# State-space stage: deeper ring of output staging buffers with one store semaphore per slot, and a shared block-diagonal spread helper

A Trainium2 kernel in raw Bass, reviewed for correctness before it was run.

## The reference

~~~python
import numpy as np
import jax
import jax.numpy as jnp
def _softmax(x, axis=-1):
    return jax.nn.softmax(x, axis=axis)
def _gelu(x):
    return jax.nn.gelu(x, approximate=True)
def _silu(x):
    return jax.nn.silu(x)
def _sigmoid(x):
    return jax.nn.sigmoid(x)
def _layernorm(x, axis=-1, eps=1e-05):
    m = jnp.mean(x, axis=axis, keepdims=True)
    v = jnp.var(x, axis=axis, keepdims=True)
    return (x - m) / jnp.sqrt(v + eps)
def _scatter_add(tgt, idx, src, axis=0):
    return tgt.at[idx].add(src)
def _segment_sum(src, seg, n):
    return jax.ops.segment_sum(src, seg, n)
kernel_name = 'mk_hybrid_d1_jaxref_r4_75da8e'
def setup_inputs(seed: int=0):
    np.random.seed(seed)
    _w = jnp.asarray
    def _L0_attn_a_setup():
        import jax, jax.numpy as jnp
        import numpy as np
        D_MODEL = 256
        N_HEAD = 16
        HEAD_DIM = D_MODEL // N_HEAD
        EPS = 1e-06
        B, T = (4, 256)
        def _eml(x, agg, eps=EPS):
            return jnp.log(jnp.abs(x) + eps) - jnp.log(agg + eps)
        def _split_heads(t):
            b, s, _ = t.shape
            return t.reshape(b, s, N_HEAD, HEAD_DIM).transpose(0, 2, 1, 3)
        key = jax.random.key(seed)
        k0, k1, k2, k3 = jax.random.split(key, 4)
        x = jax.random.normal(k0, (B, T, D_MODEL), dtype=jnp.float32)
        bound = 0.1 / np.sqrt(D_MODEL)
        w_qkv = jax.random.uniform(k1, (3 * D_MODEL, D_MODEL), jnp.float32, -bound, bound)
        w_ky = jax.random.uniform(k2, (D_MODEL, D_MODEL), jnp.float32, -bound, bound)
        w_proj = jax.random.uniform(k3, (D_MODEL, D_MODEL), jnp.float32, -bound, bound)
        return {'x': x, 'w_qkv': w_qkv, 'w_ky': w_ky, 'w_proj': w_proj}
    _L0_attn_a_in = _L0_attn_a_setup()
    def _L0_attn_b_setup():
        import jax, jax.numpy as jnp
        import numpy as np
        D_MODEL = 256
        EXP = 2
        D_IN = D_MODEL * EXP
        D_STATE = 16
        CONV_D = 4
        BATCH = 4
        SEQ = 512
        def _rmsnorm(x, w, eps=1e-06):
            return x * jax.lax.rsqrt(jnp.mean(x * x, axis=-1, keepdims=True) + eps) * w
        key = jax.random.key(seed)
        ks = jax.random.split(key, 8)
        sd = 1.0 / np.sqrt(D_MODEL)
        sdi = 1.0 / np.sqrt(D_IN)
        return {'x': jax.random.normal(ks[0], (BATCH, SEQ, D_MODEL), jnp.float32), 'norm_w': jnp.ones((D_MODEL,), jnp.float32), 'Win': jax.random.normal(ks[1], (D_MODEL, D_IN), jnp.float32) * sd, 'b_in': jnp.zeros((D_IN,), jnp.float32), 'conv_w': jax.random.normal(ks[2], (D_IN, 1, CONV_D), jnp.float32) * 0.5, 'conv_b': jnp.zeros((D_IN,), jnp.float32), 'A': jax.random.normal(ks[3], (D_IN, D_STATE, D_STATE), jnp.float32) * 0.1, 'Bm': jax.random.normal(ks[4], (D_IN, D_STATE, 1), jnp.float32), 'Cm': jax.random.normal(ks[5], (D_IN, 1, D_STATE), jnp.float32), 'Wout': jax.random.normal(ks[6], (D_IN, D_MODEL), jnp.float32) * sdi, 'b_out': jnp.zeros((D_MODEL,), jnp.float32)}
    _L0_attn_b_in = _L0_attn_b_setup()
    def _L0_ffn_setup():
        import jax, jax.numpy as jnp
        import numpy as np
        B, S, D, H, E = (8, 512, 256, 1024, 16)
        key = jax.random.key(seed)
        ks = jax.random.split(key, 4)
        sd = 1.0 / np.sqrt(D).astype(np.float32)
        sh = 1.0 / np.sqrt(H).astype(np.float32)
        return {'x': jax.random.normal(ks[0], (B, S, D), jnp.float32), 'Wg': jax.random.normal(ks[1], (D, E), jnp.float32) * sd, 'bg': jnp.zeros((E,), jnp.float32), 'W1': jax.random.normal(ks[2], (E, D, H), jnp.float32) * sd, 'b1': jnp.zeros((E, H), jnp.float32), 'W2': jax.random.normal(ks[3], (E, H, D), jnp.float32) * sh, 'b2': jnp.zeros((E, D), jnp.float32)}
    _L0_ffn_in = _L0_ffn_setup()
    _d = {'L0_attn_a_x': _L0_attn_a_in['x'], 'L0_attn_a_w_qkv': _L0_attn_a_in['w_qkv'], 'L0_attn_a_w_ky': _L0_attn_a_in['w_ky'], 'L0_attn_a_w_proj': _L0_attn_a_in['w_proj'], 'L0_attn_b_norm_w': _L0_attn_b_in['norm_w'], 'L0_attn_b_Win': _L0_attn_b_in['Win'], 'L0_attn_b_b_in': _L0_attn_b_in['b_in'], 'L0_attn_b_conv_w': _L0_attn_b_in['conv_w'], 'L0_attn_b_conv_b': _L0_attn_b_in['conv_b'], 'L0_attn_b_A': _L0_attn_b_in['A'], 'L0_attn_b_Bm': _L0_attn_b_in['Bm'], 'L0_attn_b_Cm': _L0_attn_b_in['Cm'], 'L0_attn_b_Wout': _L0_attn_b_in['Wout'], 'L0_attn_b_b_out': _L0_attn_b_in['b_out'], 'L0_ffn_Wg': _L0_ffn_in['Wg'], 'L0_ffn_bg': _L0_ffn_in['bg'], 'L0_ffn_W1': _L0_ffn_in['W1'], 'L0_ffn_b1': _L0_ffn_in['b1'], 'L0_ffn_W2': _L0_ffn_in['W2'], 'L0_ffn_b2': _L0_ffn_in['b2']}
    _x0 = _d['L0_attn_a_x']
    _d['L0_attn_a_x'] = jax.random.normal(jax.random.fold_in(jax.random.key(seed), 1), (16, 512, 256), dtype=_x0.dtype)
    del _x0
    return _d
def reference(L0_attn_a_x, L0_attn_a_w_qkv, L0_attn_a_w_ky, L0_attn_a_w_proj, L0_attn_b_norm_w, L0_attn_b_Win, L0_attn_b_b_in, L0_attn_b_conv_w, L0_attn_b_conv_b, L0_attn_b_A, L0_attn_b_Bm, L0_attn_b_Cm, L0_attn_b_Wout, L0_attn_b_b_out, L0_ffn_Wg, L0_ffn_bg, L0_ffn_W1, L0_ffn_b1, L0_ffn_W2, L0_ffn_b2):
    def _L0_attn_a_ref(x, w_qkv, w_ky, w_proj):
        import jax, jax.numpy as jnp
        import numpy as np
        D_MODEL = 256
        N_HEAD = 16
        HEAD_DIM = D_MODEL // N_HEAD
        EPS = 1e-06
        B, T = (4, 256)
        def _eml(x, agg, eps=EPS):
            return jnp.log(jnp.abs(x) + eps) - jnp.log(agg + eps)
        def _split_heads(t):
            b, s, _ = t.shape
            return t.reshape(b, s, N_HEAD, HEAD_DIM).transpose(0, 2, 1, 3)
        b, t, _ = x.shape
        qkv = x @ w_qkv.T
        q, k, v = jnp.split(qkv, 3, axis=-1)
        q, k, v = (_split_heads(q), _split_heads(k), _split_heads(v))
        scale = 1.0 / np.sqrt(HEAD_DIM)
        L = jnp.einsum('bhqd,bhkd->bhqk', q, k) * scale
        mask = jnp.tril(jnp.ones((t, t), dtype=L.dtype))[None, None]
        k_y = _split_heads(x @ w_ky.T)
        L_y = jnp.einsum('bhqd,bhkd->bhqk', q, k_y) * scale
        agg = jnp.sum(jnp.exp(jnp.clip(L_y, -15.0, 15.0)) * mask, axis=-1, keepdims=True) + EPS
        r = _eml(L, agg)
        w = jax.nn.softplus(r) * mask
        A = w / (jnp.sum(w, axis=-1, keepdims=True) + EPS)
        out = jnp.einsum('bhqk,bhkd->bhqd', A, v)
        out = out.transpose(0, 2, 1, 3).reshape(b, t, D_MODEL)
        return out @ w_proj.T
    def _L0_attn_b_ref(x, norm_w, Win, b_in, conv_w, conv_b, A, Bm, Cm, Wout, b_out):
        import jax, jax.numpy as jnp
        import numpy as np
        D_MODEL = 256
        EXP = 2
        D_IN = D_MODEL * EXP
        D_STATE = 16
        CONV_D = 4
        BATCH = 4
        SEQ = 512
        def _rmsnorm(x, w, eps=1e-06):
            return x * jax.lax.rsqrt(jnp.mean(x * x, axis=-1, keepdims=True) + eps) * w
        res = x
        h = _rmsnorm(x, norm_w)
        u = h @ Win + b_in
        u = u.transpose(0, 2, 1)
        u = jax.lax.conv_general_dilated(u, conv_w, window_strides=(1,), padding=[(CONV_D - 1, 0)], feature_group_count=D_IN, dimension_numbers=('NCH', 'OIH', 'NCH')) + conv_b[None, :, None]
        u = u.transpose(0, 2, 1)
        Bv = Bm[:, :, 0]
        Cv = Cm[:, 0, :]
        def step(hc, u_t):
            hc = jnp.einsum('bdr,drs->bds', hc, A) + u_t[:, :, None] * Bv[None]
            y = jnp.einsum('bds,ds->bd', hc, Cv)
            return (hc, y)
        h0 = jnp.zeros((x.shape[0], D_IN, D_STATE), u.dtype)
        _, ys = jax.lax.scan(step, h0, u.transpose(1, 0, 2))
        y = ys.transpose(1, 0, 2)
        return y @ Wout + b_out + res
    def _L0_ffn_ref(x, Wg, bg, W1, b1, W2, b2):
        import jax, jax.numpy as jnp
        import numpy as np
        B, S, D, H, E = (8, 512, 256, 1024, 16)
        d = x.shape[-1]
        xf = x.reshape(-1, d)
        n_tok = xf.shape[0]
        n_exp = Wg.shape[1]
        cap = -(-n_tok // n_exp)
        score = jax.nn.softmax(xf @ Wg + bg, axis=-1)
        gate = jnp.max(score, axis=-1)
        idx = jnp.argmax(score, axis=-1)
        onehot = jax.nn.one_hot(idx, n_exp, dtype=jnp.int32)
        pos = jnp.sum((jnp.cumsum(onehot, axis=0) - 1) * onehot, axis=-1)
        keep = pos < cap
        safe_pos = jnp.where(keep, pos, cap - 1)
        buf = jnp.zeros((n_exp, cap, d), x.dtype).at[idx, safe_pos].add(jnp.where(keep[:, None], xf, 0.0))
        h = jax.nn.relu(jnp.einsum('ecd,edh->ech', buf, W1) + b1[:, None, :])
        y = jnp.einsum('ech,ehd->ecd', h, W2) + b2[:, None, :]
        out = y[idx, safe_pos] * gate[:, None]
        out = jnp.where(keep[:, None], out, 0.0)
        return out.reshape(x.shape)
    x = L0_attn_a_x
    x = x + _L0_attn_a_ref(_layernorm(x, axis=-1), L0_attn_a_w_qkv, L0_attn_a_w_ky, L0_attn_a_w_proj)
    x = x + _L0_ffn_ref(_layernorm(x, axis=-1), L0_ffn_Wg, L0_ffn_bg, L0_ffn_W1, L0_ffn_b1, L0_ffn_W2, L0_ffn_b2)
    x = x + _L0_attn_b_ref(_layernorm(x, axis=-1), L0_attn_b_norm_w, L0_attn_b_Win, L0_attn_b_b_in, L0_attn_b_conv_w, L0_attn_b_conv_b, L0_attn_b_A, L0_attn_b_Bm, L0_attn_b_Cm, L0_attn_b_Wout, L0_attn_b_b_out)
    x = x + _L0_ffn_ref(_layernorm(x, axis=-1), L0_ffn_Wg, L0_ffn_bg, L0_ffn_W1, L0_ffn_b1, L0_ffn_W2, L0_ffn_b2)
    return x
_drawn_inputs = setup_inputs
def setup_inputs(seed=0):
    import zlib
    import numpy as np
    out = dict(_drawn_inputs(seed))
    spreads = {'L0_attn_b_norm_w': (1.0, 0.2),
     'L0_attn_b_b_in': (0.0, 0.1),
     'L0_attn_b_conv_b': (0.0, 0.1),
     'L0_attn_b_b_out': (0.0, 0.381),
     'L0_ffn_bg': (0.0, 0.1),
     'L0_ffn_b1': (0.0, 0.421),
     'L0_ffn_b2': (0.0, 0.294)}
    factors = {'L0_attn_a_w_qkv': 8.0, 'L0_attn_a_w_ky': 8.0, 'L0_attn_a_w_proj': 8.0}
    for name, (base, spread) in spreads.items():
        noise = np.random.default_rng([zlib.crc32(name.encode()), seed]).standard_normal(out[name].shape)
        drawn = base * np.exp(spread * noise) if base else spread * noise
        out[name] = jnp.asarray(drawn.astype(out[name].dtype))
    for name, factor in factors.items():
        out[name] = (out[name] * factor).astype(out[name].dtype)
    return out
~~~

## The kernel before

This version passed the check below.

Parts that the change does not touch are left out, as marked.

~~~python
import concourse.bass as bass
from concourse import mybir
from contextlib import ExitStack
P = 128
F32 = mybir.dt.float32
F32R = mybir.dt.float32r
U32 = mybir.dt.uint32
I32 = mybir.dt.int32
ALU = mybir.AluOpType
ACT = mybir.ActivationFunctionType
AX = mybir.AxisListType
BATCH, SEQ, D = 16, 512, 256
NTOK = BATCH * SEQ
TILES = SEQ // P
DC = D // P
HEADS, HD = 16, 16
HPC = P // HD
PAIRS = HEADS // 2
VW = 32
EXPERTS, HID = 16, 1024
CAP = NTOK // EXPERTS
HC = HID // P
DIN = 512
NST = 16
CHUNK = 32
NCH = SEQ // CHUNK
QC = DIN // P
GRP = P // CHUNK
NPAIR = CHUNK // 2
KW = 4
COLS = TILES * (TILES + 1) // 2 * P
PLACE = {512: 0, 384: 512, 128: 896, 256: 1024}
START = 1
LN_EPS = 1e-5
EPS = 1e-6
LIMIT = 60.0
def constants(nc, sb):
# ... lines 38 to 50 left out
    with nc.semaphore("made") as made, nc.semaphore("bits") as bits, nc.Block() as block:
# ... lines 52 to 94 left out
    return c
def apart(eng, c):
    if eng.engine == mybir.EngineType.DVE:
        return eng.memset(c["spare"][:, 0:1], 0.0)
# ... lines 99 to 107 left out
def attention(nc, c, x, wqkv, wky, wproj, x1):
# ... lines 109 to 112 left out
    STATS_AT, NORM_AT = 5, 9
    FACTORS_AT = 11
    RING = 8
    with ExitStack() as ctx:
        def sb(name, shape, dt=F32):
            return ctx.enter_context(nc.sbuf_tensor(name, shape, dt))
        def sem(name, software=False):
            s = ctx.enter_context(nc.semaphore(name))
# ... lines 121 to 157 left out
        ps = ctx.enter_context(nc.psum_tensor("a_ps", [P, 8, 512], F32))
# ... lines 159 to 201 left out
        def _(sp):
# ... lines 203 to 206 left out
            def turn(b, last):
                sp.wait_ge(x1_stored, START + 16 * b)
                sp.dma_start(x_res[:, :, :], x_t[bass.ds(b, 1)].rearrange("a p t d -> p (a t) d")
                             if not last else x_t[BATCH - 1]).then_inc(xres_loaded, 16)
                if not last:
                    sp.wait_ge(xn_ready, START + b + 1)
# ... lines 213 to 215 left out
                sp.dma_start(x1_t[bass.ds(b, 1)].rearrange("a p t d -> p (a t) d") if not last
                             else x1_t[BATCH - 1], x_res[:, :, :]).then_inc(x1_stored, 16)
            with sp.Fori(0, BATCH - 1) as b:
                turn(b, False)
# ... lines 220 to 222 left out
        def _(pool):
# ... lines 224 to 229 left out
            def turn(b, last):
                pool.wait_ge(misc_read, START + 10 * b + 4)
                for h in range(HEADS):
                    if h >= 4:
                        pool.wait_ge(e_scores, START + HEADS * b + h - 3)
                    pool.tensor_tensor(qm[:, h % 4, :], qT[:, h // HPC, :],
                                       head_of[:, h % HPC:h % HPC + 1].broadcast_to([P, SEQ]), ALU.mult).then_inc(qm_ready, 1)
                for h in range(HEADS):
                    if h % HPC == 0:
# ... lines 239 to 241 left out
                    pool.tensor_tensor(q2m[:, h % 4, :], q2T[:, h // HPC, :],
                                       head_of[:, h % HPC:h % HPC + 1].broadcast_to([P, SEQ]), ALU.mult).then_inc(q2m_ready, 1)
                    if h == NORM_AT and not last:
                        rms(b + 1)
# ... lines 246 to 250 left out
        def _(pe):
# ... lines 252 to 260 left out
            def project(b, first):
                for m in range(2, 10):
                    pe.wait_ge(misc_read, START + 10 * b + (2 if m == 2 else m - 1))
                    if m < 4 and not first:
                        if m == 2:
# ... lines 266 to 385 left out
        def _(act):
            def project(b):
                for m in range(10):
# ... lines 389 to 395 left out
                    else:
                        t = 2 * (m - 8)
                        dst = v[:, t:t + 2, :, 0:HD].rearrange("p t h d -> p (t h) d")
                        src = src.rearrange("p (t d) -> p t d", d=HD)
                    act.activation(dst, src, ACT.Copy).then_inc(misc_read, 1)
            def turn(b, last_turn):
                for h in range(HEADS):
# ... lines 403 to 437 left out
        def _(dve):
# ... lines 439 to 458 left out
            def turn(b, last_turn):
# ... lines 460 to 476 left out
                def scale_q(k):
                    dve.wait_ge(rT_full, START + 2 * b + k + 1)
                    dve.wait_ge(q2m_ready, START + HEADS * b)
                    dve.tensor_tensor(q2T[:, k, :], ps[:, 6 + k, :], qT[:, k, :], ALU.mult).then_inc(q2_done, 1)
                for h in range(HEADS):
                    dve.wait_ge(e_scores, START + HEADS * b + h + 1)
# ... lines 483 to 519 left out
                for t in range(TILES):
                    n = 4 * (TILES * b + t)
                    dve.wait_ge(cv_full, START + TILES * b + t + 1)
                    dve.tensor_tensor(t1[:, :, :], ps[:, t, 0:HEADS * (HD + 1)].rearrange("p (h d) -> p h d", h=HEADS),
                                      shift[:, t, :].unsqueeze(2).broadcast_to([P, HEADS, HD + 1]),
                                      ALU.mult).then_inc(norm_step, 1)
                    dve.wait_ge(norm_step, START + n + 1)
                    dve.tensor_tensor(t2[:, :, :], t1[:, :, :], av[:, t, :, 0:HD + 1], ALU.add).then_inc(norm_step, 1)
# ... lines 528 to 532 left out
                    dve.tensor_tensor(o[:, t, :].rearrange("p (h d) -> p h d", h=HEADS), t2[:, :, 0:HD],
                                      rden[:, :].unsqueeze(2).broadcast_to([P, HEADS, HD]),
                                      ALU.mult).then_inc(o_ready, 1)
                dve.wait_ge(xres_loaded, START + 16 * b + 16)
                for k in range(2):
# ... lines 538 to 546 left out
def route(nc, c, tag, x_rows, wg, bg, buf, gates, slots):
# ... lines 548 to 550 left out
    NT = NTOK // P
    half = NT // 2 * EXPERTS
    primed = []
    with ExitStack() as ctx:
        def sb(name, shape, dt=F32):
            return ctx.enter_context(nc.sbuf_tensor(f"{tag}_{name}", shape, dt))
        def sem(name, software=False):
            s = ctx.enter_context(nc.semaphore(f"{tag}_{name}"))
# ... lines 559 to 590 left out
        ps = ctx.enter_context(nc.psum_tensor(f"{tag}_ps", [P, 8, 512], F32))
# ... lines 592 to 616 left out
        def _(sp):
            sp.dma_start(wg_sb[:, :, :], wg.rearrange("(c p) e -> p c e", p=P)).then_inc(weights_in, 16)
            sp.dma_start(bg_sb[:, :], bg.rearrange("(a e) -> a e", a=1).broadcast_to([P, EXPERTS])).then_inc(weights_in, 16)
            for u in range(2):
                sp.dma_start(x[:, u], x_t[u]).then_inc(x_loaded[u], 16)
# ... lines 622 to 768 left out
def experts(nc, c, tag, buf, w1, b1, w2, b2, y_rows):
    ident = c["ident"]
    primed = []
    with ExitStack() as ctx:
        def sb(name, shape, dt=F32):
            return ctx.enter_context(nc.sbuf_tensor(f"{tag}_{name}", shape, dt))
        def sem(name, software=False):
            s = ctx.enter_context(nc.semaphore(f"{tag}_{name}"))
# ... lines 777 to 787 left out
        ps = ctx.enter_context(nc.psum_tensor(f"{tag}_ps", [P, 8, 512], F32))
# ... lines 789 to 804 left out
        LOADS = 5
        @block.sync
        def _(sp):
            def load(e, u):
                for dst, src in ((rows[:, u], buf_t[bass.ds(e, 1)].rearrange("a p t d -> p (a t) d")),
# ... lines 810 to 812 left out
                                 (b2_sb[:, u], b2[bass.ds(e, 1), :].broadcast_to([P, D]))):
                    sp.dma_start(dst, src).then_inc(loaded[u], 16)
            def store(e, u):
                sp.wait_ge(y_ready, START + TILES * (e + 1))
                sp.dma_start(y_t[bass.ds(e, 1)].rearrange("a p t d -> p (a t) d"), y[:, u]).then_inc(y_stored[u], 16)
            for u in range(2):
                load(u, u)
# ... lines 820 to 825 left out
            for u in range(2):
                sp.wait_ge(y_stored[u], START + 16 * EXPERTS // 2)
        @block.gpsimd
        def _(pool):
# ... lines 830 to 839 left out
            with pool.Fori(0, EXPERTS // 2 - 1) as i:
                for u in range(2):
                    pool.wait_ge(h_full, START + HC * (2 * i + u + 1))
                    split(2 * i + u + 2, u, i + 2)
        def experts_in_turn(eng, first, turn):
            first(0, 0, 1)
            with eng.Fori(0, EXPERTS // 2 - 1) as i:
# ... lines 847 to 902 left out
        def _(dve):
# ... lines 904 to 908 left out
            def turn(e, u, n, more):
                if more:
                    low_rows(e + 1, 1 - u, n + u)
                dve.wait_ge(loaded[u], START + 16 * LOADS * n)
                dve.wait_ge(y_stored[u], START + 16 * (n - 1))
                for t in range(TILES):
                    dve.wait_ge(y_full, START + TILES * e + t + 1)
# ... lines 916 to 918 left out
def combine_out(nc, c, x_rows, y_rows, gates, slots, out):
    groups = NTOK // (TILES * P)
    primed = []
    with ExitStack() as ctx:
        def sb(name, shape, dt=F32):
            return ctx.enter_context(nc.sbuf_tensor(f"c_{name}", shape, dt))
        def sem(name, software=False):
            s = ctx.enter_context(nc.semaphore(f"c_{name}"))
# ... lines 927 to 984 left out
def settle(nc, c, x_rows, y_rows, gates, slots, norm_w, b_out, xr_rows, hT_d):
# ... lines 986 to 988 left out
    with ExitStack() as ctx:
        def sb(name, shape, dt=F32):
            return ctx.enter_context(nc.sbuf_tensor(f"n_{name}", shape, dt))
        def sem(name, software=False):
            s = ctx.enter_context(nc.semaphore(f"n_{name}"))
# ... lines 994 to 1012 left out
        ps = ctx.enter_context(nc.psum_tensor("n_ps", [P, 2, 512], F32))
# ... lines 1014 to 1034 left out
        def _(sp):
            sp.dma_start(nw[:, :], norm_w).then_inc(weights_in, 16)
            sp.dma_start(bo[:, :], b_out.rearrange("(a e) -> a e", a=1).broadcast_to([P, D])).then_inc(weights_in, 16)
            def load(g, u):
                sp.dma_start(x[:, u], x_t[bass.ds(g, 1)].rearrange("a p t d -> p (a t) d")).then_inc(x_loaded[u], 16)
# ... lines 1040 to 1053 left out
        def _(pool):
# ... lines 1055 to 1063 left out
            def turn(g, u, last):
# ... lines 1065 to 1070 left out
                pool.wait_ge(xb_stored, START + 16 * g)
                pool.tensor_tensor(xb[:, :, :], xr[:, :, :], bo[:, :].unsqueeze(1).broadcast_to([P, TILES, D]),
                                   ALU.add).then_inc(xb_ready, 1)
            gather(0, 0)
# ... lines 1075 to 1100 left out
        def _(dve):
# ... lines 1102 to 1104 left out
            def turn(g, u, n, last_turn):
# ... lines 1106 to 1117 left out
                for t in range(TILES):
                    last = dve.scalar_tensor_tensor(out=x2[:, t, :], in0=y[:, u, t, :], scalar=gates[:, bass.ds(g * TILES + t, 1)],
                                                    in1=x[:, u, t, :], op0=ALU.mult, op1=ALU.add)
                last.then_inc(x2_ready, 1)
                dve.wait_ge(x2_ready, START + g + 1)
# ... lines 1123 to 1130 left out
                for t in range(TILES):
                    last = dve.tensor_scalar(res[:, t, :], x2[:, t, :], mv[:, 0, t, 0:1], rstd[:, 0, t:t + 1],
                                             ALU.subtract, ALU.mult)
                link(last)
                for t in range(TILES):
# ... lines 1136 to 1138 left out
                    last = dve.bn_aggr(mv[:, 1, t, :], stats[:, 1, t, :])
                link(last)
                link(dve.tensor_tensor(square[:, :], mv[:, 1, :, 0], mv[:, 1, :, 0], ALU.mult))
                dve.scalar_tensor_tensor(out=veps[:, 1, :], in0=mv[:, 1, :, 1], scalar=EPS, in1=square[:, :],
                                         op0=ALU.add, op1=ALU.add).then_inc(veps_ready, 1)
                dve.wait_ge(xb_ready, START + g)
                dve.tensor_tensor(xr[:, :, :], x2[:, :, :], res[:, :, :], ALU.add).then_inc(xr_ready, 1)
                dve.wait_ge(rstd_ready, START + 2 * g + 2)
                dve.wait_ge(hT_full, START + g)
                for t in range(TILES):
                    last = dve.tensor_scalar(h[:, t, :], res[:, t, :], rstd[:, 1, t:t + 1], None, ALU.mult)
                last.then_inc(h_ready, 1)
                assert done[0] == steps, done
            take_slots(0, 0)
            with dve.Fori(0, groups // 2 - 1) as i:
                for u in range(2):
                    turn(2 * i + u, u, i + 1, False)
            for u in range(2):
                turn(groups - 2 + u, u, groups // 2, u == 1)
def state_space(nc, c, hT_d, win, b_in, conv_w, conv_b, a_bd, at_bd, b_bd, b_col, c_col, yT_d):
    ident, head_of, group_of = c["ident"], c["head_of"], c["group_of"]
    primed = []
    with ExitStack() as ctx:
        def sb(name, shape, dt=F32):
            return ctx.enter_context(nc.sbuf_tensor(f"s_{name}", shape, dt))
        def sem(name, software=False):
            s = ctx.enter_context(nc.semaphore(f"s_{name}"))
            primed.append((s, software))
            return s
        win_sb = sb("win", [P, DC, P])
        bias = sb("bias", [P, 2])
        taps = sb("taps", [P, KW])
        pw = sb("pw", [P, NPAIR, P + CHUNK])
        qv = sb("qv", [P, NPAIR, CHUNK + P])
        cb = sb("cb", [P, 2, NPAIR])
        at = sb("at", [P, NPAIR, P])
        bb = sb("bb", [P, NPAIR, 8])
        wo = sb("wo", [P, NPAIR, CHUNK])
        k_sb = sb("k", [8, NPAIR, CHUNK])
        zero = sb("zero", [P, CHUNK])
        tc_rev = sb("tc_rev", [P, CHUNK, CHUNK])
        tc_sb = sb("tc", [P, CHUNK, CHUNK])
        tbd = sb("tbd", [P, CHUNK, P])
        obd = sb("obd", [P, CHUNK, P])
        rbd = sb("rbd", [P, CHUNK, P])
        hb = sb("hb", [P, 2, DC, SEQ])
        upad = sb("upad", [P, 2, KW - 1 + SEQ])
        acc = sb("acc", [P, SEQ])
        ut = sb("ut", [P, CHUNK, NCH, BATCH])
        xs = sb("xs", [P, NPAIR, NCH, BATCH])
        yts = sb("yts", [P, 2, SEQ])
        ps = ctx.enter_context(nc.psum_tensor("s_ps", [P, 8, 512], F32))
        kpad = nc.dram_tensor("s_kpad", (GRP, NPAIR, 2, 2 * CHUNK), F32, kind="Internal").ap()
        zeroed = sem("zeroed")
        kpad_zero = sem("kpad_zero")
        loaded = sem("loaded")
        hb_loaded = [sem(f"hb_loaded{u}") for u in range(2)]
        first_ready = sem("first_ready")
        proj_full = sem("proj_full")
        u_ready = sem("u_ready")
        conv_step = sem("conv_step")
        ut_ready = sem("ut_ready")
        ring_full = sem("ring_full")
        act_read = sem("act_read")
        dve_read = sem("dve_read")
        k_stored = sem("k_stored")
        tc_loaded = sem("tc_loaded")
        tc_turned = sem("tc_turned")
        v_spread = sem("v_spread")
        o_spread = sem("o_spread")
        t_spread = sem("t_spread")
        yt_ready = sem("yt_ready")
        y_stored = [sem(f"y_stored{u}") for u in range(2)]
        prime(nc, primed)
        block = ctx.enter_context(nc.Block())
        groups = [range(3 * g, min(3 * g + 3, NPAIR)) for g in range((NPAIR + 2) // 3)]
        uses, reader = [], []
        def plan(key, who):
            uses.append(key)
            reader.append(who)
        for level in range(5):
            for g in range(len(groups)):
                plan(("P", level, g), "act")
                plan(("Q", level, g), "act")
        plan(("O",), "act")
        plan(("K",), "act")
        for n in range(8):
            plan(("R", n), "act")
        for n in range(8):
            plan(("S", n), "act")
        for s in range(4):
            for n in range(8):
                plan(("X", s, n), "dve")
            if s < 3:
                for g in range(len(groups)):
                    plan(("P", 5 + s, g), "act")
                    if s < 2:
                        plan(("Q", 5 + s, g), "act")
        for n in range(NPAIR):
            plan(("Y", n), "act" if n % 2 else "dve")
        NU = len(uses)
        number = {key: n for n, key in enumerate(uses)}
        read_by = [reader[:n + 1].count(reader[n]) for n in range(NU)]
        NA, ND = reader.count("act"), reader.count("dve")
        reads = {"act": (act_read, NA), "dve": (dve_read, ND)}
        def bank(key):
            return 2 + number[key] % 6
        def wait_read(eng, q, key):
            n = number[key]
            s, per = reads[reader[n]]
            eng.wait_ge(s, START + per * q + read_by[n])
        @block.sync
        def _(sp):
            sp.wait_ge(zeroed, START + 2)
            rows = kpad.rearrange("g p j n -> (g p j) n")
            sp.dma_start(rows[:, 0:CHUNK], zero[:, :]).then_inc(kpad_zero, 16)
            sp.wait_ge(kpad_zero, START + 16)
            def load(q):
                one = bass.ds(q, 1)
                for dst, src in ((pw[:, :, 0:P], a_bd[one].rearrange("a p i n -> p (a i) n")),
                                 (qv[:, :, CHUNK:], at_bd[one].rearrange("a p i n -> p (a i) n")),
                                 (at[:, :, :], at_bd[one].rearrange("a p i n -> p (a i) n")),
                                 (cb[:, 0, :], c_col[one].rearrange("a p i -> p (a i)")),
                                 (cb[:, 1, :], b_col[one].rearrange("a p i -> p (a i)")),
                                 (bb[:, :, :], b_bd[one].rearrange("a p i n -> p (a i) n")),
                                 (win_sb[:, :, :], win[one].rearrange("a p c n -> p (a c) n")),
                                 (bias[:, 0:1], b_in[one].rearrange("a p n -> p (a n)")),
                                 (bias[:, 1:2], conv_b[one].rearrange("a p n -> p (a n)")),
                                 (taps[:, :], conv_w[one].rearrange("a p n -> p (a n)"))):
                    sp.dma_start(dst, src).then_inc(loaded, 16)
            def rows_of(b):
                sp.dma_start(hb[:, b % 2], hT_d[:, :, b * SEQ:(b + 1) * SEQ]).then_inc(hb_loaded[b % 2], 16)
            def turn(q, last):
                for b in range(2, BATCH):
                    sp.wait_ge(proj_full, START + BATCH * q + b - 1)
                    rows_of(b)
                wait_read(sp, q, ("K",))
                for j in range(2):
                    sp.dma_start(kpad[:, :, j, CHUNK:], k_sb[GRP * j:GRP * (j + 1)]).then_inc(k_stored, 16)
                sp.wait_ge(k_stored, START + 32 * q + 32)
                for g in range(GRP):
                    src = bass.AP(kpad.tensor, g * CHUNK * 2 * CHUNK + 1,
                                  [[1, CHUNK], [2 * CHUNK, CHUNK], [1, CHUNK]])
                    sp.dma_start(tc_rev[CHUNK * g:CHUNK * (g + 1)], src).then_inc(tc_loaded, 16)
                if not last:
                    sp.wait_ge(ring_full, START + NU * q + number[("X", 3, 7)] + 1)
                    for b in range(2):
                        rows_of(b)
                    load(q + 1)
                for b in range(BATCH):
                    sp.wait_ge(yt_ready, START + BATCH * q + b + 1)
                    sp.dma_start(yT_d[bass.ds(q, 1), :, b * SEQ:(b + 1) * SEQ].rearrange("a p n -> p (a n)"),
                                 yts[:, b % 2, :]).then_inc(y_stored[b % 2], 16)
            load(0)
            for b in range(2):
                rows_of(b)
            with sp.Fori(0, QC - 1) as q:
                turn(q, False)
            turn(QC - 1, True)
            for u in range(2):
                sp.wait_ge(y_stored[u], START + 16 * QC * BATCH // 2)
        @block.gpsimd
        def _(pool):
            pool.memset(zero[:, :], 0.0).then_inc(zeroed, 1)
            pool.memset(upad[:, :, 0:KW - 1], 0.0).then_inc(zeroed, 1)
            def spread(out, src, mask):
                return pool.tensor_tensor(out.rearrange("p i (g t) -> p i g t", g=GRP),
                                          src.unsqueeze(2).broadcast_to([P, src.shape[1], GRP, CHUNK]),
                                          mask.unsqueeze(1).unsqueeze(3).broadcast_to([P, src.shape[1], GRP, CHUNK]),
                                          ALU.mult)
            with pool.Fori(0, QC) as q:
                wait_read(pool, q, ("Q", 4, len(groups) - 1))
                for j in range(2):
                    last = spread(tbd[:, j::2, :], qv[:, :, 0:CHUNK], head_of[:, GRP * j:GRP * (j + 1)])
                last.then_inc(v_spread, 1)
                wait_read(pool, q, ("O",))
                for j in range(2):
                    last = spread(obd[:, j::2, :], wo[:, :, :], head_of[:, GRP * j:GRP * (j + 1)])
                last.then_inc(o_spread, 1)
                wait_read(pool, q, ("R", 7))
                pool.wait_ge(tc_turned, START + q + 1)
                spread(tbd[:, :, :], tc_sb[:, :, :], group_of[:, :]).then_inc(t_spread, 1)
        @block.tensor
        def _(pe):
            pe.wait_ge(zeroed, START + 2)
            with pe.Fori(0, QC) as q:
                pe.wait_ge(loaded, START + 160 * q + 160)
                pe.wait_ge(first_ready, START + 2 * q + 2)
                pe.wait_ge(act_read, START + NA * q)
                pe.wait_ge(dve_read, START + ND * q)
                def begin(key):
                    n = number[key]
                    if n >= 6:
                        wait_read(pe, q, uses[n - 6])
                    return bank(key)
                def project(b):
                    pe.wait_ge(hb_loaded[b % 2], START + 16 * (BATCH // 2) * q + 16 * (b // 2 + 1))
                    if b >= 2:
                        pe.wait_ge(u_ready, START + BATCH * q + b - 1)
                    else:
                        pe.wait_ge(u_ready, START + BATCH * q)
                    for k in range(DC):
                        last = pe.matmul(ps[:, b % 2, :], win_sb[:, k, :], hb[:, b % 2, k, :],
                                         start=(k == 0), stop=(k == DC - 1))
                    last.then_inc(proj_full, 1)
                def square(level, g):
                    w = 2 ** level if level < 5 else 0
                    if level:
                        wait_read(pe, q, ("Q", level - 1, g))
                    for side in "PQ":
# ... lines 1349 to 1352 left out
                        for n, p in enumerate(groups[g]):
                            if side == "P":
                                stay, move = qv[:, p, CHUNK:], pw[:, p, 0:P + w]
                            else:
                                stay, move = pw[:, p, 0:P], qv[:, p, CHUNK - w:]
                            last = pe.matmul(ps[:, bk, n * (P + w):(n + 1) * (P + w)], stay, move,
                                             start=True, stop=True)
# ... lines 1360 to 1377 left out
                for n in range(8):
                    bk = begin(("R", n))
                    for i in range(4):
                        last = pe.transpose(ps[:, bk, i * P:(i + 1) * P], tbd[:, 4 * n + i, :], ident[:, :])
                    last.then_inc(ring_full, 1)
                pe.wait_ge(ut_ready, START + BATCH * (q + 1))
# ... lines 1384 to 1394 left out
                for s in range(4):
                    far = 2 ** s
                    for n in range(8):
                        wait_read(pe, q, ("X", s - 1, n) if s else ("S", n))
                        bk = begin(("X", s, n))
                        for m in range(2):
# ... lines 1401 to 1404 left out
                    if s < 3:
                        for g in range(len(groups)):
                            square(5 + s, g)
                        wait_read(pe, q, ("P", 5 + s, len(groups) - 1))
                pe.wait_ge(t_spread, START + q + 1)
                pe.wait_ge(o_spread, START + q + 1)
                wait_read(pe, q, ("X", 3, 7))
                for n in range(NPAIR):
                    bk = begin(("Y", n))
                    for j in range(2):
                        i = 2 * n + j
                        pe.matmul(ps[:, bk, j * per:(j + 1) * per], tbd[:, i, :],
                                  ut[:, i, :, :].rearrange("p c b -> p (c b)"), start=True, stop=False)
                        last = pe.matmul(ps[:, bk, j * per + BATCH:(j + 1) * per], obd[:, i, :],
                                         xs[:, n, 0:NCH - 1, :].rearrange("p c b -> p (c b)"), start=False, stop=True)
                    last.then_inc(ring_full, 1)
        def full(eng, q, key):
            eng.wait_ge(ring_full, START + NU * q + number[key] + 1)
        @block.scalar
        def _(act):
            with act.Fori(0, QC) as q:
                act.wait_ge(loaded, START + 160 * q + 160)
                act.wait_ge(o_spread, START + q)
                act.activation(pw[:, :, P], cb[:, 0, :], ACT.Copy).then_inc(first_ready, 1)
                act.activation(qv[:, :, CHUNK - 1], cb[:, 1, :], ACT.Copy).then_inc(first_ready, 1)
                act.wait_ge(k_stored, START + 32 * q)
                def take(b):
# ... lines 1432 to 1436 left out
                def squared(level, g):
                    w = 2 ** level if level < 5 else 0
                    a, z = groups[g][0], groups[g][-1] + 1
                    full(act, q, ("Q", level, g) if ("Q", level, g) in number else ("P", level, g))
                    for side in "PQ":
                        key = (side, level, g)
                        if key not in number:
                            continue
                        src = ps[:, bank(key), 0:(z - a) * (P + w)].rearrange("p (i n) -> p i n", n=P + w)
                        if side == "P":
                            if w:
                                act.activation(pw[:, a:z, P + w:P + 2 * w], src[:, :, P:], ACT.Copy)
                            last = act.activation(pw[:, a:z, 0:P], src[:, :, 0:P], ACT.Copy)
                        else:
                            if w:
                                act.activation(qv[:, a:z, CHUNK - 2 * w:CHUNK - w], src[:, :, 0:w], ACT.Copy)
                            last = act.activation(qv[:, a:z, CHUNK:], src[:, :, w:], ACT.Copy)
                        last.then_inc(act_read, 1)
                steps = [(level, g) for level in range(5) for g in range(len(groups))]
# ... lines 1456 to 1459 left out
                full(act, q, ("O",))
                act.activation(wo[:, :, :].rearrange("p i n -> p (i n)"), ps[:, bank(("O",)), :], ACT.Copy)\
                   .then_inc(act_read, 1)
                full(act, q, ("K",))
# ... lines 1464 to 1481 left out
        def _(dve):
            dve.wait_ge(zeroed, START + 2)
            with dve.Fori(0, QC) as q:
                dve.wait_ge(loaded, START + 160 * q + 160)
                for b in range(BATCH):
                    dve.wait_ge(u_ready, START + BATCH * q + b + 1)
                    dve.wait_ge(ut_ready, START + BATCH * q + b)
                    u = upad[:, b % 2, :]
                    dve.tensor_scalar(acc[:, :], u[:, KW - 1:], taps[:, KW - 1:KW], bias[:, 1:2], ALU.mult, ALU.add)\
                       .then_inc(conv_step, 1)
                    for k in range(1, KW):
                        dve.wait_ge(conv_step, START + KW * (BATCH * q + b) + k)
                        dve.scalar_tensor_tensor(out=acc[:, :], in0=u[:, KW - 1 - k:KW - 1 - k + SEQ],
                                                 scalar=taps[:, KW - 1 - k:KW - k], in1=acc[:, :],
                                                 op0=ALU.mult, op1=ALU.add).then_inc(conv_step, 1)
                    dve.wait_ge(conv_step, START + KW * (BATCH * q + b) + KW)
                    dve.transpose(ut[:, :, :, b].rearrange("p i c -> p c i"),
                                  acc[:, :].rearrange("p (c t) -> p c t", t=CHUNK)).then_inc(ut_ready, 1)
                dve.wait_ge(tc_loaded, START + 16 * GRP * (q + 1))
                dve.wait_ge(t_spread, START + q)
                apart(dve, c)
                dve.stream_shuffle(tc_sb[:, :, :].rearrange("p i t -> p (i t)"),
                                   tc_rev[:, :, :].rearrange("p i t -> p (i t)"),
                                   mask=[CHUNK - 1 - k for k in range(CHUNK)]).then_inc(tc_turned, 1)
                for s in range(4):
                    far = 2 ** s
                    n_cols = (NCH - far) * BATCH
                    for n in range(8):
                        full(dve, q, ("X", s, n))
                        src = ps[:, bank(("X", s, n)), :].rearrange("p (i n) -> p i n", i=2)[:, :, 0:n_cols]
                        dst = xs[:, 2 * n:2 * n + 2, far:, :].rearrange("p i c b -> p i (c b)")
                        dve.tensor_tensor(dst, src, dst, ALU.add).then_inc(dve_read, 1)
                for n in range(0, NPAIR, 2):
                    full(dve, q, ("Y", n))
                    dve.tensor_copy(ut[:, 2 * n:2 * n + 2, :, :].rearrange("p i c b -> p (i c b)"),
                                    ps[:, bank(("Y", n)), :]).then_inc(dve_read, 1)
                wait_read(dve, q, ("Y", NPAIR - 1))
                wait_read(dve, q, ("Y", NPAIR - 2))
                for b in range(BATCH):
                    if b >= 2:
                        dve.wait_ge(y_stored[b % 2], START + 16 * (BATCH // 2) * q + 16 * (b // 2))
                    else:
                        dve.wait_ge(y_stored[b % 2], START + 16 * (BATCH // 2) * q)
                    dve.transpose(yts[:, b % 2, :].rearrange("p (c t) -> p c t", t=CHUNK),
                                  ut[:, :, :, b].rearrange("p i c -> p c i")).then_inc(yt_ready, 1)
                dve.wait_ge(yt_ready, START + BATCH * (q + 1))
def project_out(nc, yT_d, wout, xr_rows, x3_rows):
    primed = []
    with ExitStack() as ctx:
        def sb(name, shape, dt=F32):
            return ctx.enter_context(nc.sbuf_tensor(f"o_{name}", shape, dt))
        def sem(name, software=False):
            s = ctx.enter_context(nc.semaphore(f"o_{name}"))
            primed.append((s, software))
            return s
        w = sb("w", [P, QC, D])
        yT = sb("yT", [P, 2, QC, SEQ])
        xr = sb("xr", [P, 2, TILES, D])
        x3 = sb("x3", [P, 2, TILES, D])
        ps = ctx.enter_context(nc.psum_tensor("o_ps", [P, 8, 512], F32))
        weights_in = sem("weights_in")
        loaded = [sem(f"loaded{u}") for u in range(2)]
        stored = [sem(f"stored{u}") for u in range(2)]
        full = sem("full")
        summed = sem("summed")
# ... lines 1547 to 1572 left out
        def _(pe):
            pe.wait_ge(weights_in, START + 16)
            with pe.Fori(0, BATCH // 2) as i:
                for u in range(2):
                    pe.wait_ge(loaded[u], START + 32 * (i + 1))
                    pe.wait_ge(summed, START + TILES * 2 * i)
                    for t in range(TILES):
                        for k in range(QC):
                            last = pe.matmul(ps[:, TILES * u + t, 0:D], yT[:, u, k, t * P:(t + 1) * P], w[:, k, :],
                                             start=(k == 0), stop=(k == QC - 1))
                        last.then_inc(full, 1)
        @block.vector
# ... lines 1585 to 1593 left out
def copy_rows(nc, src, dst):
    with nc.semaphore("filled") as filled, nc.Block() as block:
        @block.sync
        def _(sp):
            sp.dma_start(dst, src).then_inc(filled, 16)
            sp.wait_ge(filled, 16)
def hybrid_block(nc, x, w_qkv, w_ky, w_proj, norm_w, win, b_in, conv_w, conv_b, a_bd, at_bd, b_bd, b_col, c_col,
                 wout, b_out, wg, bg, w1, b1, w2, b2, out):
    def dram(name, shape):
        return nc.dram_tensor(name, shape, F32, kind="Internal").ap()
# ... lines 1604 to 1608 left out
    hT = dram("hT", (P, DC, NTOK))
    yT = dram("yT", (QC, P, NTOK))
    with ExitStack() as ctx:
        def sb(name, shape, dt):
            return ctx.enter_context(nc.sbuf_tensor(name, shape, dt))
# ... lines 1614 to 1626 left out
def layouts(i):
    import numpy as np
    def groups(a):
        a = a.reshape(QC, GRP, NPAIR, 2, *a.shape[1:])
        return a.transpose(0, 2, 3, 1, *range(4, a.ndim)).reshape(QC, NPAIR, 8, *a.shape[4:])
    def diagonal(a):
        q, p, e, n, m = a.shape
        out = np.zeros((q, e, n, p, e, m), a.dtype)
        for k in range(e):
            out[:, k, :, :, k, :] = a[:, :, k].transpose(0, 2, 1, 3)
        return out.reshape(q, e * n, p, e * m)
    A = groups(i["L0_attn_b_A"])
    B = groups(i["L0_attn_b_Bm"])
    C = groups(i["L0_attn_b_Cm"].transpose(0, 2, 1))
    def column(a):
        return a.reshape(QC, NPAIR, P).transpose(0, 2, 1)
    return {
        "x": i["L0_attn_a_x"],
        "w_qkv": i["L0_attn_a_w_qkv"].T,
        "w_ky": i["L0_attn_a_w_ky"].T,
        "w_proj": i["L0_attn_a_w_proj"].T,
        "norm_w": i["L0_attn_b_norm_w"].reshape(DC, P).T,
        "win": i["L0_attn_b_Win"].reshape(DC, P, QC, P).transpose(2, 1, 0, 3),
        "b_in": i["L0_attn_b_b_in"].reshape(QC, P, 1),
        "conv_w": i["L0_attn_b_conv_w"].reshape(QC, P, KW),
# ... lines 1652 to 1666 left out
def kernel(**inputs):
# ... lines 1668 to 1672 left out
    for name, a in layouts({k: np.asarray(v) for k, v in inputs.items()}).items():
        a = np.ascontiguousarray(a)
        arrays[f"in_{name}"] = a
        args[name] = nc.dram_tensor(f"in_{name}", a.shape, mybir.dt.from_np(a.dtype), kind="ExternalInput").ap()
    out = nc.dram_tensor("out", (BATCH, SEQ, D), F32, kind="ExternalOutput").ap()
# ... lines 1678 to 1681 left out
~~~

## The change

The transposed state-space outputs are staged in `yts` before their stores to `yT_d`. The ring grows from two slots to `YB = 8`, each slot with its own `y_stored` semaphore, so the Vector engine can run up to eight batches ahead of the stores. The `spread` helper moves out of the GpSimd block and takes the engine as an argument, with the same operands and the same three uses.

~~~diff
--- before.py
+++ after.py
@@ -1156,8 +1156,9 @@
             for u in range(2):
                 turn(groups - 2 + u, u, groups // 2, u == 1)
 def state_space(nc, c, hT_d, win, b_in, conv_w, conv_b, a_bd, at_bd, b_bd, b_col, c_col, yT_d):
     ident, head_of, group_of = c["ident"], c["head_of"], c["group_of"]
+    YB = 8
     primed = []
     with ExitStack() as ctx:
         def sb(name, shape, dt=F32):
             return ctx.enter_context(nc.sbuf_tensor(f"s_{name}", shape, dt))
@@ -1185,9 +1186,9 @@
         upad = sb("upad", [P, 2, KW - 1 + SEQ])
         acc = sb("acc", [P, SEQ])
         ut = sb("ut", [P, CHUNK, NCH, BATCH])
         xs = sb("xs", [P, NPAIR, NCH, BATCH])
-        yts = sb("yts", [P, 2, SEQ])
+        yts = sb("yts", [P, YB, SEQ])
         ps = ctx.enter_context(nc.psum_tensor("s_ps", [P, 8, 512], F32))
         kpad = nc.dram_tensor("s_kpad", (GRP, NPAIR, 2, 2 * CHUNK), F32, kind="Internal").ap()
         zeroed = sem("zeroed")
         kpad_zero = sem("kpad_zero")
@@ -1207,9 +1208,9 @@
         v_spread = sem("v_spread")
         o_spread = sem("o_spread")
         t_spread = sem("t_spread")
         yt_ready = sem("yt_ready")
-        y_stored = [sem(f"y_stored{u}") for u in range(2)]
+        y_stored = [sem(f"y_stored{u}") for u in range(YB)]
         prime(nc, primed)
         block = ctx.enter_context(nc.Block())
         groups = [range(3 * g, min(3 * g + 3, NPAIR)) for g in range((NPAIR + 2) // 3)]
         uses, reader = [], []
@@ -1246,8 +1247,13 @@
         def wait_read(eng, q, key):
             n = number[key]
             s, per = reads[reader[n]]
             eng.wait_ge(s, START + per * q + read_by[n])
+        def spread(eng, out, src, mask):
+            return eng.tensor_tensor(out.rearrange("p i (g t) -> p i g t", g=GRP),
+                                     src.unsqueeze(2).broadcast_to([P, src.shape[1], GRP, CHUNK]),
+                                     mask.unsqueeze(1).unsqueeze(3).broadcast_to([P, src.shape[1], GRP, CHUNK]),
+                                     ALU.mult)
         @block.sync
         def _(sp):
             sp.wait_ge(zeroed, START + 2)
             rows = kpad.rearrange("g p j n -> (g p j) n")
@@ -1287,38 +1293,33 @@
                     load(q + 1)
                 for b in range(BATCH):
                     sp.wait_ge(yt_ready, START + BATCH * q + b + 1)
                     sp.dma_start(yT_d[bass.ds(q, 1), :, b * SEQ:(b + 1) * SEQ].rearrange("a p n -> p (a n)"),
-                                 yts[:, b % 2, :]).then_inc(y_stored[b % 2], 16)
+                                 yts[:, b % YB, :]).then_inc(y_stored[b % YB], 16)
             load(0)
             for b in range(2):
                 rows_of(b)
             with sp.Fori(0, QC - 1) as q:
                 turn(q, False)
             turn(QC - 1, True)
-            for u in range(2):
-                sp.wait_ge(y_stored[u], START + 16 * QC * BATCH // 2)
+            for u in range(YB):
+                sp.wait_ge(y_stored[u], START + 16 * QC * BATCH // YB)
         @block.gpsimd
         def _(pool):
             pool.memset(zero[:, :], 0.0).then_inc(zeroed, 1)
             pool.memset(upad[:, :, 0:KW - 1], 0.0).then_inc(zeroed, 1)
-            def spread(out, src, mask):
-                return pool.tensor_tensor(out.rearrange("p i (g t) -> p i g t", g=GRP),
-                                          src.unsqueeze(2).broadcast_to([P, src.shape[1], GRP, CHUNK]),
-                                          mask.unsqueeze(1).unsqueeze(3).broadcast_to([P, src.shape[1], GRP, CHUNK]),
-                                          ALU.mult)
             with pool.Fori(0, QC) as q:
                 wait_read(pool, q, ("Q", 4, len(groups) - 1))
                 for j in range(2):
-                    last = spread(tbd[:, j::2, :], qv[:, :, 0:CHUNK], head_of[:, GRP * j:GRP * (j + 1)])
+                    last = spread(pool, tbd[:, j::2, :], qv[:, :, 0:CHUNK], head_of[:, GRP * j:GRP * (j + 1)])
                 last.then_inc(v_spread, 1)
                 wait_read(pool, q, ("O",))
                 for j in range(2):
-                    last = spread(obd[:, j::2, :], wo[:, :, :], head_of[:, GRP * j:GRP * (j + 1)])
+                    last = spread(pool, obd[:, j::2, :], wo[:, :, :], head_of[:, GRP * j:GRP * (j + 1)])
                 last.then_inc(o_spread, 1)
                 wait_read(pool, q, ("R", 7))
                 pool.wait_ge(tc_turned, START + q + 1)
-                spread(tbd[:, :, :], tc_sb[:, :, :], group_of[:, :]).then_inc(t_spread, 1)
+                spread(pool, tbd[:, :, :], tc_sb[:, :, :], group_of[:, :]).then_inc(t_spread, 1)
         @block.tensor
         def _(pe):
             pe.wait_ge(zeroed, START + 2)
             with pe.Fori(0, QC) as q:
@@ -1517,13 +1518,10 @@
                                     ps[:, bank(("Y", n)), :]).then_inc(dve_read, 1)
                 wait_read(dve, q, ("Y", NPAIR - 1))
                 wait_read(dve, q, ("Y", NPAIR - 2))
                 for b in range(BATCH):
-                    if b >= 2:
-                        dve.wait_ge(y_stored[b % 2], START + 16 * (BATCH // 2) * q + 16 * (b // 2))
-                    else:
-                        dve.wait_ge(y_stored[b % 2], START + 16 * (BATCH // 2) * q)
-                    dve.transpose(yts[:, b % 2, :].rearrange("p (c t) -> p c t", t=CHUNK),
+                    dve.wait_ge(y_stored[b % YB], START + 16 * (BATCH // YB) * q + 16 * (b // YB))
+                    dve.transpose(yts[:, b % YB, :].rearrange("p (c t) -> p c t", t=CHUNK),
                                   ut[:, :, :, b].rearrange("p i c -> p c i")).then_inc(yt_ready, 1)
                 dve.wait_ge(yt_ready, START + BATCH * (q + 1))
 def project_out(nc, yT_d, wout, xr_rows, x3_rows):
     primed = []
~~~

## The check

The check is the build for the chip, then a run in the instruction-level simulator with its race detector on. The run must end, and the outputs must be finite and agree with the reference within bounds. The ways it can end:

A. it passes
B. a data race: two accesses to the same memory (SBUF, PSUM or DRAM) that nothing orders, a PSUM bank conflict among them
C. a semaphore race: a wait that different increments can meet, or an increment or clear that is not ordered with a wait and can change what the wait sees
D. deadlock or hang: instructions wait on each other for ever, whether the build finds the cycle, the simulator stops, or the run times out
E. NaN or inf turns up in an output or on the way
F. wrong values: finite, but they differ from the reference by more than the check allows
G. a read of memory that was never written or still holds another tile's data, or an access out of bounds
H. the build refuses the kernel: no space, an operand or instruction that the hardware rules do not allow, or a check of the builder such as low-precision accumulation
I. the chip stops the program with an error

## The review, before the run

**Slot reuse in `yts`.** DVE writes slot `b % 8` and SP's DMA reads it. The read is ordered after the write by `sp.wait_ge(yt_ready, START + BATCH * q + b + 1)`, because DVE issues its transposes in order and each adds one.

The rewrite is ordered after the read by `dve.wait_ge(y_stored[b % YB], START + 16 * (BATCH // YB) * q + 16 * (b // YB))`. With numbers, this is 1 + 32q for b = 0..7 and 17 + 32q for b = 8..15. Each slot is stored twice per trip, which adds 32.
- At q = 0, b = 3 the wait is for 1, the primed value, and it passes.
- At q = 0, b = 11 the wait is for 17, so the store of b = 3 has landed.
- At q = 1, b = 3 the wait is for 33, so both stores of trip 0 on slot 3 have landed.

The count is exact in every trip.

**Semaphore sharing between DMAs.** The next store on `y_stored[u]` is issued only after a `yt_ready` increment. That increment comes from a transpose which waited for the previous store's full count. At most one DMA per semaphore is in flight, so partial increments from two transfers cannot mix.

**Drain.** SP ends with `START + 16 * QC * BATCH // YB` = 1 + 128 for all eight semaphores. Each slot receives 2 stores × 4 trips × 16 = 128. All reads of `yts` and writes of `yT_d` have therefore landed before the block ends and `project_out` reads the rows.

**Deadlock.** DVE at b = 8 needs store 0. SP issues store 0 after the first transpose, and nothing SP waits for before it depends on b = 8. `ring_full` for ("X", 3, 7) comes before the Y stage. The ring only loosens the earlier two-slot pacing.

**Ordering once given by the tighter waits.**
- `ut` is safe: DVE waits for both last Y reads before the transposes, then for `yt_ready` at `START + BATCH * (q + 1)` before the next trip.
- ACT's next Y writes into `ut` follow PE's wait on all of the next trip's `ut_ready`, hence DVE's old reads.
- `kpad` and `tc_rev` reuse is ordered through `tc_loaded`, `tc_turned`, `dve_read` and PE's wait at the top of its trip. None of that passes through `y_stored`.
- `hb` and weight reloads keep their `proj_full` and `ring_full` waits.

**Space.** `yts` goes from 4 KiB to 16 KiB per partition. The visible tensors of this stage add up to about 168 KiB: `ut` 32, `xs`, `tbd`, `obd` and `rbd` 16 each, `pw` and `qv` 10 each, `at` and `hb` 8 each, and so on. The Trainium skill's SBUF page gives about 208 KiB usable, which leaves some 40 KiB for constants, gates and slots. PSUM is unchanged.

**Semaphores.** The stage goes from about 22 to 28, far below 256. The new ones are made by `sem(...)` before `prime(nc, primed)`, so they start at 1 like the others.

**The helper.** `spread(eng, ...)` uses only module constants and its arguments. All three call sites pass `pool`. Shapes, masks and the waits around them are as before. `YB` is defined before every use.

**Uninitialised reads, layout, numerics.** Each transpose writes a whole 512-column slot before its store. Both access patterns keep their shape, and the slot offset is a multiple of 2 KiB. The arithmetic is unchanged.

**Least trusted place.** The rewritten `y_stored` wait deserves the least trust, with the space taken by unseen outer tensors second. The wait's numbers close, and the space margin is wide.

Chances: A 95, B 1.5, C 1, D 0.5, E 0.2, F 0.5, G 0.3, H 0.8, I 0.2.

Forecast: A

## The result

The version passed the check.

## Which parts matter

Each of these was run through the same check:

- the change without its part at lines 1189 to 1211 (from `yts = sb("yts", [P, 2, SEQ])`) of the kernel before: was refused by the build ("IndexError: index 2 for dimension 1 is out of range [0, 2) for [128, 2, 512]. Note bass does not support negative indexing. /   line 1620, in hybrid_block: state_space(nc, c, hT, win, b_in, conv_w, conv_b, a_bd, at_bd, b_bd, b_col, c_col, yT) /   line 1256, in state_space: @block.sync")

## Why

The deeper ring passes because four things were resized together: the slots, the semaphores, the per-trip wait and the final drain. The two counts below were not varied by any run.

**Slot rewrite against the store in flight.** DVE waits with `dve.wait_ge(y_stored[b % YB], START + 16 * (BATCH // YB) * q + 16 * (b // YB))`. With `BATCH` 16 and `YB` 8, each slot is stored twice per trip, which adds 32.
- For b = 0 to 7 the wait is for 1 + 32q, so every store of that slot in earlier trips has landed.
- For b = 8 to 15 it is for 17 + 32q, so the store of b − 8 has landed too.

A leftover `BATCH // 2` in this line would ask for 1 + 128 at q = 1, where slot 0 can hold only 33. DVE would then wait for ever (not run).

**Two stores on one semaphore.** `y_stored = [sem(f"y_stored{u}") for u in range(YB)]` gives each slot its own count. SP issues the store of b after `yt_ready` has counted the transpose of b. That transpose waited for the slot's previous store (that of b − 8, or of b + 8 in the trip before), so at most one store per semaphore is in flight.

If two semaphores had stayed, indexed by `b % 2` over eight slots, up to four stores could have been in flight on one count. The Trainium skill's page "DMA: Bandwidth & Descriptors" says a DMA's 16 increments come from engines that finish independently, so a wait can be met by a mixture. That would be a semaphore race (not run).

**Drain.** `sp.wait_ge(y_stored[u], START + 16 * QC * BATCH // YB)` asks for 129. The stores give 16 × 2 × 4 = 128 on top of the starting 1. With the old `// 2` it would have asked for 513, and SP would have hung. With the old `range(2)`, slots 2 to 7 would have had no final wait before `yT_d` is read (both not run).

**Looser pacing elsewhere.** DVE can now enter the next trip while up to eight stores are outstanding, where before it was two. Of the buffers listed here, `ut` and `tc_rev` do not rely on `y_stored`, while `yts` does.
- `ut` is held by `dve.wait_ge(yt_ready, START + BATCH * (q + 1))`.
- `tc_rev` is written by SP only after it has issued all stores of the trip before, and is read after `tc_loaded`.
- `yts` has its own per-slot wait.

**The moved helper.** `spread` keeps its operands, and all three callers pass `pool`, so the engine, the order and the waits stay as they were.

**The run with a part left out.** Keeping `yts = sb("yts", [P, 2, SEQ])` together with the rest of that part was refused with "index 2 for dimension 1 is out of range [0, 2) for [128, 2, 512]". That is the shape of the old `yts`, reached at b = 2 in SP's store. It shows that the declaration of `yts` must grow with the index; the build stopped before the length of the semaphore list was tested. It tests no count.

**Not settled.** No run changes a wait value alone, so which counts are tight follows from arithmetic over the code. The starting value of 1 comes from `prime`, whose body is not printed. Whether eight slots are faster than two is not measured here.

## On a chip

The pass shows ordering and values in the simulator, not how far the eight stores overlap or whether the stage gets faster on a chip. That a full count of 16 means the data has landed, which every rewrite of `yts` relies on, rests on the skill's DMA page. No chip run is shown.

## The review in hindsight

The forecast was right. What decided it was working the rewritten `y_stored` wait with numbers: "this is 1 + 32q for b = 0..7 and 17 + 32q for b = 8..15", set against two stores per slot per trip. It then put the drain at "1 + 128", which matches the increments exactly.

The second useful step was to ask what the old tight waits had protected by accident. The review followed `ut`, `kpad`, `tc_rev` and `hb` one by one, which is where a deeper ring could have uncovered a missing order.

The space sum of about 168 KiB agrees with the declarations. The build that passed confirms that the unseen outer tensors fit as well. The statement that the new semaphores "start at 1 like the others" rested on the unprinted `prime`; the passing run agrees with it. No real flaw stands out.

## What to carry to other kernels

When a staging ring gets deeper, change its declaration, its semaphores, the index, the per-trip wait and the final drain together, and recompute each wait as the starting value plus 16 for every earlier store of that slot, those of past trips and those of this trip. Give each slot its own DMA semaphore, because the increments of two transfers in flight on one count can mix. Then list the buffers that the old, tighter wait happened to order, and find for each one another wait that still does so.
